# A change to a kernel

A Trainium2 kernel in Tile for eight cores. Each change is traced through the code before it is run; then its result is given, and at the end why.

## The inputs

From the reference program:

~~~python
kernel_name = 'mk_recurrent_d1_jaxref_r4_dbd21a'
_drawn_inputs = setup_float32
def setup_float32(seed: int=0):
    np.random.seed(seed)
    _w = jnp.asarray
    def _L0_attn_setup():
        import jax, jax.numpy as jnp
        import numpy as np
        K_FACTOR = 0.5
        key = jax.random.key(0)
        k1, k2, k3, k4 = jax.random.split(key, 4)
        B, S, H, I = (1, 512, 1024, 2752)
        x = jax.random.normal(k1, (B, S, H), dtype=jnp.float32)
        w_gate = jax.random.normal(k2, (I, H), dtype=jnp.float32) * 0.02
        w_up = jax.random.normal(k3, (I, H), dtype=jnp.float32) * 0.02
        w_down = jax.random.normal(k4, (H, I), dtype=jnp.float32) * 0.02
        return {'x': x, 'w_gate': w_gate, 'w_up': w_up, 'w_down': w_down}
    _L0_attn_in = _L0_attn_setup()
    def _L0_ffn_setup():
        import jax, jax.numpy as jnp
        import numpy as np
        D = 1024
        F = 2752
        B, S = (4, 512)
        key = jax.random.key(0)
        k_x, k_g, k_u, k_d = jax.random.split(key, 4)
        scale = 0.02
        return {'x': jax.random.normal(k_x, (B, S, D), dtype=jnp.float32), 'W_gate': jax.random.normal(k_g, (F, D), dtype=jnp.float32) * scale, 'W_up': jax.random.normal(k_u, (F, D), dtype=jnp.float32) * scale, 'W_down': jax.random.normal(k_d, (D, F), dtype=jnp.float32) * scale}
    _L0_ffn_in = _L0_ffn_setup()
    _d = {'L0_attn_x': _L0_attn_in['x'], 'L0_attn_w_gate': _L0_attn_in['w_gate'], 'L0_attn_w_up': _L0_attn_in['w_up'], 'L0_attn_w_down': _L0_attn_in['w_down'], 'L0_ffn_W_gate': _L0_ffn_in['W_gate'], 'L0_ffn_W_up': _L0_ffn_in['W_up'], 'L0_ffn_W_down': _L0_ffn_in['W_down']}
    _x0 = _d['L0_attn_x']
    _d['L0_attn_x'] = jax.random.normal(jax.random.fold_in(jax.random.key(0), 1), (4, 512, 1024), dtype=_x0.dtype)
    del _x0
    return _d
def setup_float32(seed=0):
    import zlib
    import numpy as np
    out = dict(_drawn_inputs(seed))
    spreads = {}
    factors = {}
    for name, (base, spread) in spreads.items():
        noise = np.random.default_rng([zlib.crc32(name.encode()), seed]).standard_normal(out[name].shape)
        drawn = base * np.exp(spread * noise) if base else spread * noise
        out[name] = jnp.asarray(drawn.astype(out[name].dtype))
    for name, factor in factors.items():
        out[name] = (out[name] * factor).astype(out[name].dtype)
    return out
def setup_inputs():
    return {k: jnp.asarray(v).astype(jnp.bfloat16) for k, v in setup_float32(0).items()}
~~~

## The kernel

This version passes the check below.

~~~python
from concourse import mybir
from concourse.masks import make_identity
F32 = mybir.dt.float32
BF = mybir.dt.bfloat16
F16 = mybir.dt.float16
U16 = mybir.dt.uint16
A = mybir.AluOpType
AF = mybir.ActivationFunctionType
ALL = ("core_a", "core_b", "hbm")
D = 1024
I = 2752
KEEP = I - I // 2
NB = 22
CUT2 = ((0, 1408), (1408, 1344))
CUT3 = ((0, 512), (512, 896), (1408, 1344))
def cuts(m):
    return CUT3 if m == 0 else CUT2
def col_groups(n):
    return [(a, min(512, n - a)) for a in range(0, n, 512)]
ROUNDS = ((0, 0, D), (1, 0, 512), (1, 512, 256), (1, 768, 256))
RG = [list(range(8))]
def input_shard_spec():
    return {
        "L0_attn_x": (("core_a", "core_b"), "hbm", None),
        "L0_attn_w_gate": (None, ALL),
        "L0_attn_w_up": (None, ALL),
        "L0_ffn_W_gate": (None, ALL),
        "L0_ffn_W_up": (None, ALL),
        "L0_attn_w_down": (ALL, None),
        "L0_ffn_W_down": (ALL, None),
    }
def kernel(tc, ins, outs):
    nc = tc.nc
    x = ins["L0_attn_x"]
    out = outs[0]
    mats = ["L0_attn_w_gate", "L0_attn_w_up", "L0_ffn_W_gate", "L0_ffn_W_up", "L0_ffn_W_down", "L0_attn_w_down"]
    with (
        tc.sbuf_pool(name="sb", bufs=1) as sb,
        tc.psum_pool(name="ps", bufs=1) as ps,
    ):
        ident = sb.tile([128, 128], BF, name="ident")
        make_identity(nc, ident[:])
        eps = sb.tile([128, 1], F32, name="eps")
        nc.vector.memset(eps[:], 1e-5)
        nat = {}
        send = {}
        send_a = sb.tile([128, 4 * NB * 128], BF, name="send_a", tag="sendA", bufs=1)
        slots = {}
        last_evac = {}
        SYNC = mybir.DependencyInfo(mybir.DependencyClass.Sync, mybir.DependencyReason.DATA)
        def load(m, j, after=None):
            t = sb.tile([128, 11 * 128], BF, name=f"nat{m}_{j}", tag="nat", bufs=4)
            nat[m, j] = t
            w = ins[mats[m]]
            off, n = cuts(m)[j]
            if m >= 4:
                dmas = [nc.sync.dma_start(out=t[:, 0:n], in_=w[:, off:off + n])]
            else:
                v = t[:].rearrange("p (b d) -> p b d", d=128)
                nb_ = n // 128
                dmas = [nc.sync.dma_start(
                    out=v[:, 0:nb_, :], in_=w[off:off + nb_ * 128, :].rearrange("(b p) d -> p b d", p=128))]
                if n % 128:
                    dmas.append(nc.sync.dma_start(out=v[0:64, nb_, :], in_=w[off + nb_ * 128:off + n, :]))
            if after is not None:
                for d_ in dmas:
                    tc.add_manual_dep(d_.ins, last_evac[after].ins.name, SYNC, reason="load order")
        def transposes(m, j):
            if m not in send:
                if m < 4:
                    send[m] = send_a[:, m * NB * 128:(m + 1) * NB * 128]
                else:
                    send[m] = sb.tile([128, NB * 128], BF, name=f"send{m}")[:]
                    nc.gpsimd.memset(send[m][64:128, 21 * 128:22 * 128], 0.0)
            s_, t_ = send[m], nat[m, j]
            off, wid = cuts(m)[j]
            blk0, nblk = off // 128, (wid + 127) // 128
            step = 4 if m == 0 else 8
            for q, b in enumerate(range(0, nblk, step)):
                n = min(step, nblk - b)
                p = ps.tile([128, 1024], BF, name="tp", tag="tp", bufs=2)
                full = n
                for k in range(n):
                    gb = blk0 + b + k
                    if gb < 21:
                        nc.tensor.transpose(p[:, k * 128:(k + 1) * 128], t_[:, (b + k) * 128:(b + k + 1) * 128], ident[:])
                    elif m < 4:
                        nc.tensor.transpose(p[:, k * 128:k * 128 + 64], t_[0:64, (b + k) * 128:(b + k + 1) * 128], ident[0:64, 0:64])
                        full = n - 1
                    else:
                        nc.tensor.transpose(p[0:64, k * 128:(k + 1) * 128], t_[:, (b + k) * 128:(b + k) * 128 + 64], ident[:])
                        full = n - 1
                c0 = (blk0 + b) * 128
                w = full * 128 + (64 if full < n and m < 4 else 0)
                cp = nc.scalar.copy if (q % 2 == 1 and m == 0) else nc.vector.tensor_copy
                last_evac[m, j] = cp(s_[:, c0:c0 + w], p[:, 0:w])
                if full < n and m >= 4:
                    last_evac[m, j] = nc.vector.tensor_copy(s_[0:64, 21 * 128:22 * 128], p[0:64, full * 128:n * 128])
            if 2 <= m < 5:
                load(m + 1, j, after=(m, j))
        def width(m, j):
            return cuts(m)[j][1] if m < 4 else 1408
        def slot_tile(m, j):
            slots[m, j] = sb.tile([128, 8, width(m, j)], BF, name=f"slot{m}_{j}", tag="slot", bufs=4)[:]
        def send_piece(cc, k, sem):
            off, w = cuts(k[0])[k[1]][0], width(*k)
            inc = cc.remote_dma_broadcast_einops(
                slots[k], send[k[0]][:, off:off + w], remote_sem=sem, repeat="R p f -> S p R f")
            cc.wait_inc(sem, inc, acquire=[slots[k]])
        def gather(k):
            slot_tile(*k)
            with tc.collective(replica_groups=RG, shared_outs=[slots[k]], sems=1) as cc:
                send_piece(cc, k, cc.sems[0])
        xs = sb.tile([128, 2, D], BF, name="xs")
        xnT = sb.tile([128, 8, 256], BF, name="xnT")
        hT = sb.tile([128, NB, 256], BF, name="hT")
        hTa = sb.tile([128, NB, 256], BF, name="hTa")
        sk = sb.tile([128, 4 * I], BF, name="sk", tag="sk", bufs=1)
        s = [sk[:, t * I:(t + 1) * I] for t in range(2)]
        key = [sk[:, (2 + t) * I:(3 + t) * I].bitcast(F16) for t in range(2)]
        kb = [key[t].bitcast(U16) for t in range(2)]
        load(0, 0)
        for t in range(2):
            nc.sync.dma_start(out=xs[:, t, :], in_=x[0, t * 128:(t + 1) * 128, :])
        load(0, 1)
        hflat = hTa[:].rearrange("p a b -> p (a b)")
        dump = [hflat[:, t * 2816:t * 2816 + I] for t in range(2)]
        cand = sb.tile([128, 1], F32, name="cand")
        cnt = sb.tile([128, 1], F32, name="cnt")
        stp = sb.tile([128, 1], F32, name="stp")
        nb = sb.tile([128, 1], F32, name="nb")
        sm = sb.tile([128, 1], F32, name="sm")
        sg1 = sb.tile([128, 1], F32, name="sg1")
        thr = sb.tile([128, 2], F32, name="thr")
        half = sb.tile([128, 1], F32, name="half")
        nc.vector.memset(cand[:], 16384.0)
        nc.vector.memset(nb[:], 0.5 - 16384.0)
        nc.vector.memset(half[:], 0.5)
        its = iter(range(15))
        def search_iter():
            it = next(its, None)
            if it is None:
                return
            step = 8192.0 / (1 << it)
            nc.vector.tensor_scalar(dump[0], kb[0], cand[:], None, A.is_ge, A.add, accum_out=cnt[:])
            nc.scalar.activation(dump[1], kb[1], AF.Sign, bias=nb[:], accum_out=sm[:])
            nc.scalar.activation(sg1[:], sm[:], AF.Sign, bias=half[:])
            if it < 14:
                nc.vector.tensor_scalar(stp[:], cnt[:], float(KEEP), 2 * step, A.is_ge, A.mult)
                nc.vector.scalar_tensor_tensor(cand[:], stp[:], -step, cand[:], A.add, A.add)
                nc.scalar.activation(nb[:], sg1[:], AF.Identity, bias=nb[:], scale=-step)
            else:
                nc.vector.tensor_scalar(stp[:], cnt[:], float(KEEP), -1.0, A.is_ge, A.add)
                nc.vector.tensor_tensor(thr[:, 0:1], stp[:], cand[:], A.add)
                nc.vector.tensor_scalar(stp[:], sg1[:], 0.0, -0.5, A.is_gt, A.add)
                nc.vector.tensor_tensor(thr[:, 1:2], stp[:], nb[:], A.subtract)
        st = [sb.tile([128, 2, 6], F32, name=f"st{t}") for t in range(2)]
        mv = [sb.tile([128, 2], F32, name=f"mv{t}") for t in range(2)]
        rs = [sb.tile([128, 1], F32, name=f"rs{t}") for t in range(2)]
        xn = [sb.tile([128, D], BF, name=f"xn{t}") for t in range(2)]
        def ln_stats(t, j):
            nc.vector.bn_stats(st[t][:, j, :], xs[:, t, j * 512:(j + 1) * 512])
            if j == 1:
                nc.vector.bn_aggr(mv[t][:], st[t][:].rearrange("p a b -> p (a b)"))
                nc.scalar.activation(rs[t][:], mv[t][:, 1:2], AF.Sqrt, bias=eps[:])
        def ln_apply(t):
            nc.vector.reciprocal(rs[t][:], rs[t][:])
            nc.vector.tensor_scalar(xn[t][:], xs[:, t, :], mv[t][:, 0:1], rs[t][:], A.subtract, A.mult)
        xp = {}
        def x_transposes(t):
            xp[t] = ps.tile([128, 8, 128], BF, name="tpx", tag="tp", bufs=2)
            for c in range(8):
                nc.tensor.transpose(xp[t][:, c, :], xn[t][:, c * 128:(c + 1) * 128], ident[:])
        def x_evac(t):
            nc.vector.tensor_copy(xnT[:, :, t * 128:(t + 1) * 128], xp[t][:])
        def warm(n):
            p = ps.tile([128, 512], F32, name="warm", tag="mm", bufs=6)
            for i in range(n):
                nc.tensor.matmul(p[:, 0:128], lhsT=ident[:], rhs=ident[:], start=True, stop=True)
        def hidden(m, j, mid, at=3):
            off = cuts(m)[j][0]
            gs = [(g, t) for g in col_groups(cuts(m)[j][1]) for t in range(2)]
            for i, ((g0, gn), t) in enumerate(gs):
                if i == at:
                    mid()
                p = ps.tile([128, 512], F32, name="mm", tag="mm", bufs=6)
                for c in range(8):
                    nc.tensor.matmul(p[:, 0:gn], lhsT=xnT[:, c, t * 128:(t + 1) * 128],
                                     rhs=slots[m, j][:, c, g0:g0 + gn], start=(c == 0), stop=(c == 7))
                o = off + g0
                if m == 0:
                    nc.scalar.activation(s[t][:, o:o + gn], p[:, 0:gn], AF.Silu)
                    nc.scalar.activation(key[t][:, o:o + gn], p[:, 0:gn], AF.Silu)
                    ku = kb[t][:, o:o + gn]
                    nc.vector.tensor_scalar(ku, ku, 0x7FFF, None, A.bitwise_and)
                else:
                    nc.vector.tensor_tensor(s[t][:, o:o + gn], p[:, 0:gn], s[t][:, o:o + gn], A.mult)
                    search_iter()
        def ffn(m, j, mid):
            for i, b in enumerate(range(0, 11, 2)):
                if i == 3:
                    mid()
                gb = b + 11 * j
                p = ps.tile([128, 512], F32, name="mm", tag="mm", bufs=6)
                n = min(2, 11 - b)
                rows = 64 if gb == NB - 1 else 128
                for q in range(n):
                    for c in range(8):
                        nc.tensor.matmul(p[0:rows, q * 256:(q + 1) * 256],
                                         lhsT=slots[m, j][:, c, (b + q) * 128:(b + q) * 128 + rows],
                                         rhs=xnT[:, c, :], start=(c == 0), stop=(c == 7))
                hv = hT[0:rows, gb:gb + n, :].rearrange("p a b -> p (a b)")
                if m == 2:
                    nc.scalar.activation(hv, p[0:rows, 0:n * 256], AF.Silu)
                    search_iter()
                else:
                    nc.vector.tensor_tensor(hv, p[0:rows, 0:n * 256], hv, A.mult)
        def mask_transposes():
            for t in range(2):
                for q in range(0, NB, 8):
                    n = min(8, NB - q)
                    c0, c1 = q * 128, min(I, (q + n) * 128)
                    nc.vector.scalar_tensor_tensor(s[t][:, c0:c1], kb[t][:, c0:c1], thr[:, t:t + 1], s[t][:, c0:c1], A.is_ge, A.mult)
                    p = ps.tile([128, 8, 128], BF, name="tph", tag="tp", bufs=2)
                    for b in range(q, q + n):
                        w = 64 if b == 21 else 128
                        nc.tensor.transpose(p[0:w, b - q, :], s[t][:, b * 128:b * 128 + w], ident[:])
                    nf = n if q + n < NB else n - 1
                    nc.vector.tensor_copy(hTa[:, q:q + nf, t * 128:(t + 1) * 128], p[:, 0:nf, :])
                    if nf < n:
                        nc.vector.tensor_copy(hTa[0:64, 21, t * 128:(t + 1) * 128], p[0:64, nf, :])
        def nop():
            pass
        E = mybir.EngineType
        with tc.manual_schedule(engines={E.PE}):
            first = sb.tile([128, 8 * 1408], BF, name="slot0_0", tag="slot", bufs=4)
            slots[0, 0] = first[:, 0:4096].rearrange("p (r f) -> p r f", r=8)
            slots[0, 1] = first[:, 4096:8 * 1408].rearrange("p (r f) -> p r f", r=8)
            for k in [(0, 2), (1, 0), (1, 1)]:
                slot_tile(*k)
            keys = [(0, 0), (0, 1), (0, 2), (1, 0), (1, 1)]
            with tc.collective(replica_groups=RG, shared_outs=[first[:]] + [slots[k] for k in keys[2:]], sems=5) as cc:
                with tc.manual_schedule(engines={E.PE, E.DVE, E.Activation}):
                    warm(10)
                    transposes(0, 0)
                    send_piece(cc, (0, 0), cc.sems[0])
                    warm(18)
                    ln_stats(0, 0)
                    ln_stats(0, 1)
                    ln_stats(1, 0)
                    ln_apply(0)
                    transposes(0, 1)
                    send_piece(cc, (0, 1), cc.sems[1])
                    x_transposes(0)
                    ln_stats(1, 1)
                    x_evac(0)
                    ln_apply(1)
                    warm(6)
                    x_transposes(1)
                    x_evac(1)
                load(0, 2, after=(0, 1))
                load(1, 0, after=(0, 1))
                hidden(0, 0, nop)
                hidden(0, 1, lambda: transposes(0, 2))
                load(1, 1, after=(0, 2))
                send_piece(cc, (0, 2), cc.sems[2])
                transposes(1, 0)
                load(2, 0, after=(1, 0))
                send_piece(cc, (1, 0), cc.sems[3])
                hidden(0, 2, lambda: transposes(1, 1))
                load(2, 1, after=(1, 1))
                send_piece(cc, (1, 1), cc.sems[4])
            transposes(2, 0)
            hidden(1, 0, nop)
            gather((2, 0))
            transposes(2, 1)
            hidden(1, 1, lambda: transposes(3, 0))
            gather((2, 1))
            transposes(3, 1)
            ffn(2, 0, lambda: transposes(4, 0))
            gather((3, 0))
            ffn(2, 1, lambda: transposes(4, 1))
            gather((3, 1))
            transposes(5, 0)
            ffn(3, 0, lambda: transposes(5, 1))
            gather((4, 0))
            ffn(3, 1, nop)
            gather((4, 1))
            gather((5, 0))
            gather((5, 1))
            mask_transposes()
            g = sb.tile([128, 2, D], F32, name="g")
            o16 = sb.tile([128, 2, D], BF, name="o16")
            ov = out[:, :, :].rearrange("a b d -> (a b) d").rearrange("(r t p) d -> t p r d", t=2, p=128)
            def dview(m, k):
                return slots[m, k // 11].rearrange("p r (b d) -> p r b d", d=128)[:, :, k % 11, :]
            def down(m, h, t, cs, wn):
                p = ps.tile([128, 512], F32, name="mm", tag="mm", bufs=6)
                for k in range(NB):
                    kr = 64 if k == 21 else 128
                    nc.tensor.matmul(p[:, 0:wn], lhsT=h[0:kr, k, t * 128:(t + 1) * 128],
                                     rhs=dview(m, k)[0:kr, cs // 128:(cs + wn) // 128, :], start=(k == 0), stop=(k == NB - 1))
                return p
            def ffn_down(t, cs, wn):
                p = down(4, hT, t, cs, wn)
                nc.scalar.activation(g[:, t, cs:cs + wn], p[:, 0:wn], AF.Silu)
            def attn_down(t, cs, wn):
                p = down(5, hTa, t, cs, wn)
                hs = slice(cs, cs + wn)
                nc.vector.tensor_tensor(g[:, t, hs], p[:, 0:wn], g[:, t, hs], A.mult)
                nc.vector.tensor_tensor(o16[:, t, hs], g[:, t, hs], xs[:, t, hs], A.add)
            recvs = {}
            def ship(cc, k):
                t, c0, wid = ROUNDS[k]
                recv = recvs[k]
                inc = cc.remote_dma_broadcast_einops(recv, o16[:, t, c0:c0 + wid], remote_sem=cc.sems[k], repeat="R p f -> S p R f")
                cc.wait_inc(cc.sems[k], inc, acquire=[recv])
                nc.sync.dma_start(out=ov[t][:, :, c0:c0 + wid], in_=recv)
            ffn_down(0, 0, 512)
            ffn_down(0, 512, 512)
            land = [sb.tile([128, 4 * I], BF, name="land0", tag="sk", bufs=1),
                    sb.tile([128, 4 * NB * 128], BF, name="land1", tag="sendA", bufs=1)]
            used = [0, 0]
            for k, (t, c0, wid) in enumerate(ROUNDS):
                u = used[t]
                used[t] += 8 * wid
                recvs[k] = land[t][:, u:u + 8 * wid].rearrange("p (r f) -> p r f", r=8)
            with tc.collective(replica_groups=RG, shared_outs=[land[0][:], land[1][:]], sems=len(ROUNDS)) as cc:
                attn_down(0, 0, 512)
                attn_down(0, 512, 512)
                ship(cc, 0)
                ffn_down(1, 0, 512)
                attn_down(1, 0, 512)
                ship(cc, 1)
                ffn_down(1, 512, 512)
                attn_down(1, 512, 256)
                ship(cc, 2)
                attn_down(1, 768, 256)
                ship(cc, 3)
~~~

## The check

Each version is built for the chip and then run in the instruction-level simulator with its race detector on. The run must end, and the outputs must be finite and agree with the reference within bounds. A version can fail by a data race, a semaphore race, a deadlock, NaN or inf, wrong values, a read of memory that it has not written, or a refusal by the build. The simulator fills memory that was never written with NaN and refuses most reads of bytes that still belong to an earlier tile. Tile gives a tile its slot at its first write; tiles of one tag take their slots in the order in which the code first writes them, while other ready work may be reordered; a deadlock over slots is found when the kernel is built. The race detector takes semaphore waits and drains, with what follows from them, as order. Queue order serves between TensorE's matmuls and transposes, except in the row-tile case below; on another engine it does not order a compute instruction's write after an earlier compute instruction's read, whatever the distance. It also counts as data races, when nothing orders them, two engines on one PSUM bank and 32-partition quadrant, reads included; two matmuls from different row tiles of one tiling mode into one bank and quadrant; and two Pool instructions in which different Q7 cores both read or both write the same 16 partitions, the cores being counted from each operand's start partition. A wait on an engine's compute instruction covers its earlier compute instructions. Most reads of SBUF or PSUM bytes last written under another tensor's name are refused, padding included.

## Change 1, to the kernel above

~~~diff
--- before.py
+++ after.py
@@ -1,3 +1,4 @@
+import concourse.bass as bass
 from concourse import mybir
 from concourse.masks import make_identity
 F32 = mybir.dt.float32
@@ -6,34 +7,34 @@
 U16 = mybir.dt.uint16
 A = mybir.AluOpType
 AF = mybir.ActivationFunctionType
+E = mybir.EngineType
 ALL = ("core_a", "core_b", "hbm")
 D = 1024
 I = 2752
+W = I // 8
 KEEP = I - I // 2
 NB = 22
-CUT2 = ((0, 1408), (1408, 1344))
-CUT3 = ((0, 512), (512, 896), (1408, 1344))
-def cuts(m):
-    return CUT3 if m == 0 else CUT2
-def col_groups(n):
-    return [(a, min(512, n - a)) for a in range(0, n, 512)]
+NP = NB * 128
+Q = I // 4
+WIN = W - 32
+LAST = Q - 32
+PIECES = {
+    0: ((0, 64), (64, 64), (128, 64), (192, 64), (256, 88)),
+    1: ((0, 128), (128, 128), (256, 88)),
+}
+CHUNKS = ((0, 8), (8, 8), (16, 6))
 ROUNDS = ((0, 0, D), (1, 0, 512), (1, 512, 256), (1, 768, 256))
 RG = [list(range(8))]
+MATS = ["L0_attn_w_gate", "L0_attn_w_up", "L0_ffn_W_gate", "L0_ffn_W_up", "L0_ffn_W_down", "L0_attn_w_down"]
 def input_shard_spec():
-    return {
-        "L0_attn_x": (("core_a", "core_b"), "hbm", None),
-        "L0_attn_w_gate": (None, ALL),
-        "L0_attn_w_up": (None, ALL),
-        "L0_ffn_W_gate": (None, ALL),
-        "L0_ffn_W_up": (None, ALL),
-        "L0_attn_w_down": (ALL, None),
-        "L0_ffn_W_down": (ALL, None),
-    }
+    spec = {name: (ALL, None) for name in MATS if "W_gate" not in name and "W_up" not in name}
+    spec["L0_attn_x"] = (("core_a", "core_b"), "hbm", None)
+    return spec
 def kernel(tc, ins, outs):
     nc = tc.nc
     x = ins["L0_attn_x"]
     out = outs[0]
-    mats = ["L0_attn_w_gate", "L0_attn_w_up", "L0_ffn_W_gate", "L0_ffn_W_up", "L0_ffn_W_down", "L0_attn_w_down"]
+    SYNC = mybir.DependencyInfo(mybir.DependencyClass.Sync, mybir.DependencyReason.DATA)
     with (
         tc.sbuf_pool(name="sb", bufs=1) as sb,
         tc.psum_pool(name="ps", bufs=1) as ps,
@@ -42,89 +43,111 @@
         make_identity(nc, ident[:])
         eps = sb.tile([128, 1], F32, name="eps")
         nc.vector.memset(eps[:], 1e-5)
-        nat = {}
-        send = {}
-        send_a = sb.tile([128, 4 * NB * 128], BF, name="send_a", tag="sendA", bufs=1)
-        slots = {}
-        last_evac = {}
-        SYNC = mybir.DependencyInfo(mybir.DependencyClass.Sync, mybir.DependencyReason.DATA)
-        def load(m, j, after=None):
-            t = sb.tile([128, 11 * 128], BF, name=f"nat{m}_{j}", tag="nat", bufs=4)
-            nat[m, j] = t
-            w = ins[mats[m]]
-            off, n = cuts(m)[j]
-            if m >= 4:
-                dmas = [nc.sync.dma_start(out=t[:, 0:n], in_=w[:, off:off + n])]
-            else:
-                v = t[:].rearrange("p (b d) -> p b d", d=128)
-                nb_ = n // 128
-                dmas = [nc.sync.dma_start(
-                    out=v[:, 0:nb_, :], in_=w[off:off + nb_ * 128, :].rearrange("(b p) d -> p b d", p=128))]
-                if n % 128:
-                    dmas.append(nc.sync.dma_start(out=v[0:64, nb_, :], in_=w[off + nb_ * 128:off + n, :]))
-            if after is not None:
-                for d_ in dmas:
-                    tc.add_manual_dep(d_.ins, last_evac[after].ins.name, SYNC, reason="load order")
-        def transposes(m, j):
-            if m not in send:
-                if m < 4:
-                    send[m] = send_a[:, m * NB * 128:(m + 1) * NB * 128]
-                else:
-                    send[m] = sb.tile([128, NB * 128], BF, name=f"send{m}")[:]
-                    nc.gpsimd.memset(send[m][64:128, 21 * 128:22 * 128], 0.0)
-            s_, t_ = send[m], nat[m, j]
-            off, wid = cuts(m)[j]
-            blk0, nblk = off // 128, (wid + 127) // 128
-            step = 4 if m == 0 else 8
-            for q, b in enumerate(range(0, nblk, step)):
-                n = min(step, nblk - b)
-                p = ps.tile([128, 1024], BF, name="tp", tag="tp", bufs=2)
-                full = n
-                for k in range(n):
-                    gb = blk0 + b + k
-                    if gb < 21:
-                        nc.tensor.transpose(p[:, k * 128:(k + 1) * 128], t_[:, (b + k) * 128:(b + k + 1) * 128], ident[:])
-                    elif m < 4:
-                        nc.tensor.transpose(p[:, k * 128:k * 128 + 64], t_[0:64, (b + k) * 128:(b + k + 1) * 128], ident[0:64, 0:64])
-                        full = n - 1
-                    else:
-                        nc.tensor.transpose(p[0:64, k * 128:(k + 1) * 128], t_[:, (b + k) * 128:(b + k) * 128 + 64], ident[:])
-                        full = n - 1
-                c0 = (blk0 + b) * 128
-                w = full * 128 + (64 if full < n and m < 4 else 0)
-                cp = nc.scalar.copy if (q % 2 == 1 and m == 0) else nc.vector.tensor_copy
-                last_evac[m, j] = cp(s_[:, c0:c0 + w], p[:, 0:w])
-                if full < n and m >= 4:
-                    last_evac[m, j] = nc.vector.tensor_copy(s_[0:64, 21 * 128:22 * 128], p[0:64, full * 128:n * 128])
-            if 2 <= m < 5:
-                load(m + 1, j, after=(m, j))
-        def width(m, j):
-            return cuts(m)[j][1] if m < 4 else 1408
-        def slot_tile(m, j):
-            slots[m, j] = sb.tile([128, 8, width(m, j)], BF, name=f"slot{m}_{j}", tag="slot", bufs=4)[:]
-        def send_piece(cc, k, sem):
-            off, w = cuts(k[0])[k[1]][0], width(*k)
-            inc = cc.remote_dma_broadcast_einops(
-                slots[k], send[k[0]][:, off:off + w], remote_sem=sem, repeat="R p f -> S p R f")
-            cc.wait_inc(sem, inc, acquire=[slots[k]])
-        def gather(k):
-            slot_tile(*k)
-            with tc.collective(replica_groups=RG, shared_outs=[slots[k]], sems=1) as cc:
-                send_piece(cc, k, cc.sems[0])
+        uniq = sb.tile([128, 1], F32, name="uniq")
         xs = sb.tile([128, 2, D], BF, name="xs")
         xnT = sb.tile([128, 8, 256], BF, name="xnT")
         hT = sb.tile([128, NB, 256], BF, name="hT")
         hTa = sb.tile([128, NB, 256], BF, name="hTa")
-        sk = sb.tile([128, 4 * I], BF, name="sk", tag="sk", bufs=1)
-        s = [sk[:, t * I:(t + 1) * I] for t in range(2)]
-        key = [sk[:, (2 + t) * I:(3 + t) * I].bitcast(F16) for t in range(2)]
+        sk = sb.tile([128, 4 * NP], BF, name="sk", tag="sk", bufs=1)
+        s = [sk[:, t * NP:(t + 1) * NP] for t in range(2)]
+        key = [sk[:, (2 + t) * NP:(3 + t) * NP].bitcast(F16) for t in range(2)]
         kb = [key[t].bitcast(U16) for t in range(2)]
-        load(0, 0)
-        for t in range(2):
-            nc.sync.dma_start(out=xs[:, t, :], in_=x[0, t * 128:(t + 1) * 128, :])
-        load(0, 1)
+        send_a = sb.tile([128, 2 * I + 6 * D], BF, name="send_a", tag="sendA", bufs=1)
+        send_d = [sb.tile([128, NB * 128], BF, name=f"send_d{i}") for i in range(2)]
+        nat = {}
+        slots = {}
+        last_tr = {}
+        def by_rank(ap):
+            return ap.rearrange("p (r f) -> p r f", r=8)
+        def load_rows(m, a0, a1, engines=(nc.sync,), after=None):
+            if m not in nat:
+                nat[m] = sb.tile([128, 12 * 256], BF, name=f"nat{m}", tag="nat", bufs=2)
+            w = ins[MATS[m]]
+            for b in range(4):
+                eng = engines[b * len(engines) // 4]
+                part = nat[m][32 * b:32 * b + 32, :]
+                cols = slice(256 * b, 256 * b + 256)
+                if m == 5:
+                    d_ = [eng.dma_start(out=part[:, 0:4 * Q].rearrange("i (a r k) -> i a r k", a=4, r=2)[:, :, r, :],
+                                        in_=w[:, W * (4 * r + b):W * (4 * r + b + 1)].rearrange("(a i) k -> i a k", i=32))
+                          for r in range(2)]
+                elif m == 4:
+                    d_ = [eng.dma_start(out=part[:, 0:4 * Q].rearrange("i (a k) -> i a k", a=4),
+                                        in_=w[:, Q * b:Q * b + Q].rearrange("(a i) k -> i a k", i=32))]
+                elif m >= 2:
+                    wv = w[:, :].rearrange("(b k) d -> k b d", b=4)
+                    d_ = []
+                    for j in range(a0, a1):
+                        o = part[:, j * D:(j + 1) * D].rearrange("i (b d) -> i b d", b=4)
+                        d_.append(eng.dma_start(out=o, in_=wv[bass.ds(offs[j], 32), :, cols]))
+                else:
+                    v = part.rearrange("i (a d) -> i a d", a=12)
+                    n = min(a1, 10)
+                    d_ = [eng.dma_start(out=v[:, a0:n, :], in_=w[32 * a0:32 * n, cols].rearrange("(a i) d -> i a d", i=32))]
+                    if a1 == 11:
+                        d_.append(eng.dma_start(out=v[:, 10, :], in_=w[WIN:W, cols]))
+                if after is not None:
+                    for q in d_:
+                        tc.add_manual_dep(q.ins, last_tr[after].ins.name, SYNC, reason="load order")
+        def send_ap(m, i):
+            if m >= 4:
+                k0, n = CHUNKS[i]
+                return send_d[m - 4][:, k0 * 128:(k0 + n) * 128]
+            if m >= 2:
+                o = 2 * I + ((m - 2) * 3 + i) * D
+                return send_a[:, o:o + D]
+            off, w = PIECES[m][i]
+            return send_a[:, m * I + off * 8:m * I + (off + w) * 8]
+        def turn(m, i):
+            if m == 5:
+                k0, n = CHUNKS[i]
+                iv = nat[m][:, 0:4 * Q].rearrange("p (a r k) -> p r a k", a=4, r=2)
+                ov = send_d[1][:].rearrange("p (c r a d) -> p r a c d", r=2, a=4, d=32)
+                c0, c1 = k0 // 2, min((k0 + n) // 2, 10)
+                for r in range(2):
+                    last_tr[m, i] = nc.vector.transpose(
+                        ov[:, r, :, c0:c1, :], iv[:, r, :, 32 * c0:32 * c1].rearrange("p a (c i) -> p a c i", i=32))
+                    if i == 2:
+                        last_tr[m, i] = nc.vector.transpose(ov[:, r, :, 10, :], iv[:, r, :, WIN:W])
+                return
+            if m == 4:
+                k0, n = CHUNKS[i]
+                iv = nat[m][:, 0:4 * Q].rearrange("p (a k) -> p a k", a=4)
+                ov = send_d[0][:].rearrange("p (c a d) -> p a c d", a=4, d=32)
+                nf = n if i < 2 else n - 1
+                last_tr[m, i] = nc.vector.transpose(
+                    ov[:, :, k0:k0 + nf, :], iv[:, :, 32 * k0:32 * (k0 + nf)].rearrange("p a (c i) -> p a c i", i=32))
+                if i == 2:
+                    nc.vector.transpose(ov[:, :, 21, :], iv[:, :, LAST:Q])
+                    tail = send_d[0][:, 21 * 128:22 * 128]
+                    last_tr[m, i] = nc.vector.tensor_scalar(tail, tail, uniq[:], None, A.mult)
+                return
+            if m >= 2:
+                sv = send_ap(m, i).rearrange("p (c b i) -> p b c i", c=8, b=4)
+                nv = nat[m][:, i * D:(i + 1) * D].rearrange("p (b c d) -> p b c d", b=4, c=8)
+                last_tr[m, i] = nc.vector.transpose(sv, nv)
+                return
+            off, w = PIECES[m][i]
+            sv = send_ap(m, i).rearrange("p (c f) -> p c f", c=8)
+            nv = nat[m][:].rearrange("p (a c d) -> p a c d", a=12, d=32)
+            nfull = w // 32
+            a0 = off // 32
+            last_tr[m, i] = nc.vector.transpose(sv[:, :, 0:32 * nfull].rearrange("p c (a i) -> p a c i", i=32), nv[:, a0:a0 + nfull])
+            if w % 32:
+                last_tr[m, i] = nc.vector.transpose(sv[:, :, w - 32:w], nv[:, 10])
+        def slot_tile(name):
+            return sb.tile([128, 8 * D], BF, name=name, tag="slot", bufs=6)
+        def width(m, i):
+            return CHUNKS[i][1] * 128 if m >= 4 else D
+        def send_piece(cc, k, sem):
+            inc = cc.remote_dma_broadcast_einops(slots[k], send_ap(*k), remote_sem=sem, repeat="R p f -> S p R f")
+            cc.wait_inc(sem, inc, acquire=[slots[k]])
+        def gather(m, i):
+            slots[m, i] = by_rank(slot_tile(f"slot{m}_{i}")[:, 0:8 * width(m, i)])
+            with tc.collective(replica_groups=RG, shared_outs=[slots[m, i]], sems=1) as cc:
+                send_piece(cc, (m, i), cc.sems[0])
         hflat = hTa[:].rearrange("p a b -> p (a b)")
-        dump = [hflat[:, t * 2816:t * 2816 + I] for t in range(2)]
+        dump = [hflat[:, t * NP:(t + 1) * NP] for t in range(2)]
         cand = sb.tile([128, 1], F32, name="cand")
         cnt = sb.tile([128, 1], F32, name="cnt")
         stp = sb.tile([128, 1], F32, name="stp")
@@ -133,10 +156,16 @@
         sg1 = sb.tile([128, 1], F32, name="sg1")
         thr = sb.tile([128, 2], F32, name="thr")
         half = sb.tile([128, 1], F32, name="half")
-        nc.vector.memset(cand[:], 16384.0)
-        nc.vector.memset(nb[:], 0.5 - 16384.0)
-        nc.vector.memset(half[:], 0.5)
         its = iter(range(15))
+        def constants():
+            nc.vector.memset(cand[:], 16384.0)
+            nc.vector.memset(nb[:], 0.5 - 16384.0)
+            nc.vector.memset(half[:], 0.5 + NP - I)
+            for v in s + kb:
+                nc.gpsimd.memset(v[:, 10 * 256:NP].rearrange("p (r i) -> p r i", i=32)[:, :, 0:8], 0)
+            nc.vector.memset(uniq[:], 1.0)
+            for b in range(4):
+                nc.vector.memset(uniq[32 * b:32 * b + 16, :], 0.0)
         def search_iter():
             it = next(its, None)
             if it is None:
@@ -157,174 +186,217 @@
         st = [sb.tile([128, 2, 6], F32, name=f"st{t}") for t in range(2)]
         mv = [sb.tile([128, 2], F32, name=f"mv{t}") for t in range(2)]
         rs = [sb.tile([128, 1], F32, name=f"rs{t}") for t in range(2)]
-        xn = [sb.tile([128, D], BF, name=f"xn{t}") for t in range(2)]
-        def ln_stats(t, j):
-            nc.vector.bn_stats(st[t][:, j, :], xs[:, t, j * 512:(j + 1) * 512])
-            if j == 1:
-                nc.vector.bn_aggr(mv[t][:], st[t][:].rearrange("p a b -> p (a b)"))
-                nc.scalar.activation(rs[t][:], mv[t][:, 1:2], AF.Sqrt, bias=eps[:])
+        xn = [sb.tile([128, D], BF, name=f"xn{t}", tag="xn", bufs=2) for t in range(2)]
+        def ln_stats(t):
+            for j in range(2):
+                nc.vector.bn_stats(st[t][:, j, :], xs[:, t, j * 512:(j + 1) * 512])
+            nc.vector.bn_aggr(mv[t][:], st[t][:].rearrange("p a b -> p (a b)"))
+            nc.scalar.activation(rs[t][:], mv[t][:, 1:2], AF.Sqrt, bias=eps[:])
         def ln_apply(t):
             nc.vector.reciprocal(rs[t][:], rs[t][:])
-            nc.vector.tensor_scalar(xn[t][:], xs[:, t, :], mv[t][:, 0:1], rs[t][:], A.subtract, A.mult)
-        xp = {}
+            nc.vector.tensor_scalar(xn[t][:].rearrange("p (c b d) -> p b c d", b=4, d=32),
+                                    xs[:, t, :].rearrange("p (b c d) -> p b c d", b=4, d=32),
+                                    mv[t][:, 0:1], rs[t][:], A.subtract, A.mult)
         def x_transposes(t):
-            xp[t] = ps.tile([128, 8, 128], BF, name="tpx", tag="tp", bufs=2)
+            p = ps.tile([128, 8, 128], BF, name="tpx", tag="tp", bufs=2)
             for c in range(8):
-                nc.tensor.transpose(xp[t][:, c, :], xn[t][:, c * 128:(c + 1) * 128], ident[:])
-        def x_evac(t):
-            nc.vector.tensor_copy(xnT[:, :, t * 128:(t + 1) * 128], xp[t][:])
+                nc.tensor.transpose(p[:, c, :], xn[t][:, c * 128:(c + 1) * 128], ident[:])
+            dst = xnT[:, :, t * 128:(t + 1) * 128]
+            if t == 0:
+                nc.scalar.copy(dst.bitcast(F32), p[:].bitcast(F32))
+            else:
+                nc.vector.tensor_copy(dst, p[:])
         def warm(n):
             p = ps.tile([128, 512], F32, name="warm", tag="mm", bufs=6)
             for i in range(n):
                 nc.tensor.matmul(p[:, 0:128], lhsT=ident[:], rhs=ident[:], start=True, stop=True)
-        def hidden(m, j, mid, at=3):
-            off = cuts(m)[j][0]
-            gs = [(g, t) for g in col_groups(cuts(m)[j][1]) for t in range(2)]
-            for i, ((g0, gn), t) in enumerate(gs):
-                if i == at:
-                    mid()
+        def nop():
+            pass
+        def hidden(m, i, mid=nop):
+            off, w = PIECES[m][i]
+            sv = slots[m, i].rearrange("p r (c f) -> p r c f", c=8)
+            per = 512 // w
+            for r0 in range(0, 8, per):
+                r1 = min(8, r0 + per)
+                n = (r1 - r0) * w
+                for t in range(2):
+                    p = ps.tile([128, 512], F32, name="mm", tag="mm", bufs=6)
+                    for c in range(8):
+                        if c == 4 and r0 == 0 and t == 0:
+                            mid()
+                        nc.tensor.matmul(p[:, 0:n], lhsT=xnT[:, c, t * 128:(t + 1) * 128],
+                                         rhs=sv[:, r0:r1, c, :], start=(c == 0), stop=(c == 7))
+                    pv = p[:, 0:n].rearrange("p (r f) -> p r f", f=w)
+                    nf = w // 32
+                    def parts(ap):
+                        v = ap.rearrange("p (c r i) -> p r c i", r=8, i=32)
+                        yield v[:, r0:r1, off // 32:off // 32 + nf, :], pv[:, :, 0:32 * nf].rearrange("p r (c i) -> p r c i", i=32)
+                        if w % 32:
+                            yield v[:, r0:r1, 10, 8:32], pv[:, :, 32 * nf:w]
+                    if m == 0:
+                        for o, v in parts(s[t]):
+                            nc.scalar.activation(o, v, AF.Silu)
+                        for o, v in parts(key[t]):
+                            nc.scalar.activation(o, v, AF.Silu)
+                    else:
+                        for o, v in parts(s[t]):
+                            nc.vector.tensor_tensor(o, v, o, A.mult)
+                        search_iter()
+        def magnitudes():
+            for t in range(2):
+                nc.vector.tensor_scalar(kb[t], kb[t], 0x7FFF, None, A.bitwise_and)
+        def ffn(m, i, mid=None):
+            k0, n = CHUNKS[i]
+            for q in range(0, n, 2):
                 p = ps.tile([128, 512], F32, name="mm", tag="mm", bufs=6)
-                for c in range(8):
-                    nc.tensor.matmul(p[:, 0:gn], lhsT=xnT[:, c, t * 128:(t + 1) * 128],
-                                     rhs=slots[m, j][:, c, g0:g0 + gn], start=(c == 0), stop=(c == 7))
-                o = off + g0
-                if m == 0:
-                    nc.scalar.activation(s[t][:, o:o + gn], p[:, 0:gn], AF.Silu)
-                    nc.scalar.activation(key[t][:, o:o + gn], p[:, 0:gn], AF.Silu)
-                    ku = kb[t][:, o:o + gn]
-                    nc.vector.tensor_scalar(ku, ku, 0x7FFF, None, A.bitwise_and)
-                else:
-                    nc.vector.tensor_tensor(s[t][:, o:o + gn], p[:, 0:gn], s[t][:, o:o + gn], A.mult)
-                    search_iter()
-        def ffn(m, j, mid):
-            for i, b in enumerate(range(0, 11, 2)):
-                if i == 3:
-                    mid()
-                gb = b + 11 * j
-                p = ps.tile([128, 512], F32, name="mm", tag="mm", bufs=6)
-                n = min(2, 11 - b)
-                rows = 64 if gb == NB - 1 else 128
-                for q in range(n):
+                for r in range(2):
                     for c in range(8):
-                        nc.tensor.matmul(p[0:rows, q * 256:(q + 1) * 256],
-                                         lhsT=slots[m, j][:, c, (b + q) * 128:(b + q) * 128 + rows],
+                        nc.tensor.matmul(p[:, r * 256:(r + 1) * 256], lhsT=slots[m, i][:, q + r, c * 128:(c + 1) * 128],
                                          rhs=xnT[:, c, :], start=(c == 0), stop=(c == 7))
-                hv = hT[0:rows, gb:gb + n, :].rearrange("p a b -> p (a b)")
+                hv = hT[:, k0 + q:k0 + q + 2, :].rearrange("p a b -> p (a b)")
                 if m == 2:
-                    nc.scalar.activation(hv, p[0:rows, 0:n * 256], AF.Silu)
+                    nc.scalar.activation(hv, p[:], AF.Silu)
                     search_iter()
                 else:
-                    nc.vector.tensor_tensor(hv, p[0:rows, 0:n * 256], hv, A.mult)
-        def mask_transposes():
-            for t in range(2):
-                for q in range(0, NB, 8):
-                    n = min(8, NB - q)
-                    c0, c1 = q * 128, min(I, (q + n) * 128)
+                    nc.vector.tensor_tensor(hv, p[:], hv, A.mult)
+                    if mid is not None:
+                        mid()
+        cuts = iter([(t, q) for t in range(2) for q in range(0, NB, 8)])
+        def mask_group():
+            nxt = next(cuts, None)
+            if nxt is None:
+                return
+            t, q = nxt
+            n = min(8, NB - q)
+            if q == 0:
+                for c0, c1 in ((0, NP // 2), (NP // 2, NP)):
                     nc.vector.scalar_tensor_tensor(s[t][:, c0:c1], kb[t][:, c0:c1], thr[:, t:t + 1], s[t][:, c0:c1], A.is_ge, A.mult)
-                    p = ps.tile([128, 8, 128], BF, name="tph", tag="tp", bufs=2)
-                    for b in range(q, q + n):
-                        w = 64 if b == 21 else 128
-                        nc.tensor.transpose(p[0:w, b - q, :], s[t][:, b * 128:b * 128 + w], ident[:])
-                    nf = n if q + n < NB else n - 1
-                    nc.vector.tensor_copy(hTa[:, q:q + nf, t * 128:(t + 1) * 128], p[:, 0:nf, :])
-                    if nf < n:
-                        nc.vector.tensor_copy(hTa[0:64, 21, t * 128:(t + 1) * 128], p[0:64, nf, :])
-        def nop():
-            pass
-        E = mybir.EngineType
+            p = ps.tile([128, 8, 128], BF, name="tph", tag="tp", bufs=2)
+            for k in range(q, q + n):
+                nc.tensor.transpose(p[:, k - q, :], s[t][:, k * 128:(k + 1) * 128], ident[:])
+            nc.vector.tensor_copy(hTa[:, q:q + n, t * 128:(t + 1) * 128], p[:, 0:n, :])
         with tc.manual_schedule(engines={E.PE}):
-            first = sb.tile([128, 8 * 1408], BF, name="slot0_0", tag="slot", bufs=4)
-            slots[0, 0] = first[:, 0:4096].rearrange("p (r f) -> p r f", r=8)
-            slots[0, 1] = first[:, 4096:8 * 1408].rearrange("p (r f) -> p r f", r=8)
-            for k in [(0, 2), (1, 0), (1, 1)]:
-                slot_tile(*k)
-            keys = [(0, 0), (0, 1), (0, 2), (1, 0), (1, 1)]
-            with tc.collective(replica_groups=RG, shared_outs=[first[:]] + [slots[k] for k in keys[2:]], sems=5) as cc:
+            first = [slot_tile(f"first{u}") for u in range(6)]
+            for i in range(5):
+                slots[0, i] = by_rank(first[i // 2][:, 4096 * (i % 2):4096 * (i % 2) + 64 * PIECES[0][i][1]])
+            for i in range(3):
+                slots[1, i] = by_rank(first[3 + i][:, 0:64 * PIECES[1][i][1]])
+            load_rows(0, 0, 2, engines=(nc.sync, nc.scalar))
+            nc.sync.dma_start(out=xs[:, 0, :], in_=x[0, 0:128, :])
+            nc.scalar.dma_start(out=xs[:, 1, :], in_=x[0, 128:256, :])
+            load_rows(0, 2, 4)
+            with tc.collective(replica_groups=RG, shared_outs=[u[:] for u in first], sems=8) as cc:
                 with tc.manual_schedule(engines={E.PE, E.DVE, E.Activation}):
+                    warm(36)
+                    turn(0, 0)
+                    send_piece(cc, (0, 0), cc.sems[0])
+                    load_rows(0, 4, 6, after=(0, 0))
+                    load_rows(0, 6, 11, after=(0, 0))
+                    ln_stats(0)
+                    turn(0, 1)
+                    send_piece(cc, (0, 1), cc.sems[1])
+                    ln_apply(0)
+                    x_transposes(0)
                     warm(10)
-                    transposes(0, 0)
-                    send_piece(cc, (0, 0), cc.sems[0])
-                    warm(18)
-                    ln_stats(0, 0)
-                    ln_stats(0, 1)
-                    ln_stats(1, 0)
-                    ln_apply(0)
-                    transposes(0, 1)
-                    send_piece(cc, (0, 1), cc.sems[1])
-                    x_transposes(0)
-                    ln_stats(1, 1)
-                    x_evac(0)
+                    ln_stats(1)
+                    turn(0, 2)
+                    send_piece(cc, (0, 2), cc.sems[2])
                     ln_apply(1)
-                    warm(6)
-                    x_transposes(1)
-                    x_evac(1)
-                load(0, 2, after=(0, 1))
-                load(1, 0, after=(0, 1))
-                hidden(0, 0, nop)
-                hidden(0, 1, lambda: transposes(0, 2))
-                load(1, 1, after=(0, 2))
-                send_piece(cc, (0, 2), cc.sems[2])
-                transposes(1, 0)
-                load(2, 0, after=(1, 0))
-                send_piece(cc, (1, 0), cc.sems[3])
-                hidden(0, 2, lambda: transposes(1, 1))
-                load(2, 1, after=(1, 1))
-                send_piece(cc, (1, 1), cc.sems[4])
-            transposes(2, 0)
-            hidden(1, 0, nop)
-            gather((2, 0))
-            transposes(2, 1)
-            hidden(1, 1, lambda: transposes(3, 0))
-            gather((2, 1))
-            transposes(3, 1)
-            ffn(2, 0, lambda: transposes(4, 0))
-            gather((3, 0))
-            ffn(2, 1, lambda: transposes(4, 1))
-            gather((3, 1))
-            transposes(5, 0)
-            ffn(3, 0, lambda: transposes(5, 1))
-            gather((4, 0))
-            ffn(3, 1, nop)
-            gather((4, 1))
-            gather((5, 0))
-            gather((5, 1))
-            mask_transposes()
-            g = sb.tile([128, 2, D], F32, name="g")
-            o16 = sb.tile([128, 2, D], BF, name="o16")
+                    constants()
+                load_rows(1, 0, 11, after=(0, 2))
+                hidden(0, 0, lambda: x_transposes(1))
+                turn(0, 3)
+                send_piece(cc, (0, 3), cc.sems[3])
+                turn(0, 4)
+                send_piece(cc, (0, 4), cc.sems[4])
+                hidden(0, 1)
+                turn(1, 0)
+                send_piece(cc, (1, 0), cc.sems[5])
+                turn(1, 1)
+                send_piece(cc, (1, 1), cc.sems[6])
+                turn(1, 2)
+                hidden(0, 2)
+                send_piece(cc, (1, 2), cc.sems[7])
+                hidden(0, 3)
+                hidden(0, 4)
+                magnitudes()
+            pid = nc.sync.partition_id()
+            p6 = pid % 6
+            offs = [32 * pid, 32 * pid + 256, nc.s_assert_within(32 * p6 - 16 * (p6 // 5) + 512, 512, LAST)]
+            load_rows(2, 0, 3)
+            load_rows(3, 0, 3)
+            hidden(1, 0)
+            turn(2, 0)
+            gather(2, 0)
+            hidden(1, 1)
+            turn(2, 1)
+            gather(2, 1)
+            turn(2, 2)
+            hidden(1, 2)
+            gather(2, 2)
+            turn(3, 0)
+            turn(3, 1)
+            turn(3, 2)
+            load_rows(4, 0, 4)
+            load_rows(5, 0, 4)
+            ffn(2, 0)
+            gather(3, 0)
+            ffn(2, 1)
+            gather(3, 1)
+            ffn(2, 2)
+            gather(3, 2)
+            turn(4, 0)
+            turn(4, 1)
+            turn(4, 2)
+            ffn(3, 0)
+            gather(4, 0)
+            turn(5, 0)
+            turn(5, 1)
+            turn(5, 2)
+            ffn(3, 1)
+            gather(4, 1)
+            ffn(3, 2, mask_group)
+            gather(4, 2)
+            gather(5, 0)
+            gather(5, 1)
+            gather(5, 2)
+            for _ in range(6):
+                mask_group()
+            g = {}
+            o16 = [sb.tile([128, D], BF, name=f"o16_{t}", tag="xn", bufs=2) for t in range(2)]
             ov = out[:, :, :].rearrange("a b d -> (a b) d").rearrange("(r t p) d -> t p r d", t=2, p=128)
-            def dview(m, k):
-                return slots[m, k // 11].rearrange("p r (b d) -> p r b d", d=128)[:, :, k % 11, :]
             def down(m, h, t, cs, wn):
                 p = ps.tile([128, 512], F32, name="mm", tag="mm", bufs=6)
                 for k in range(NB):
-                    kr = 64 if k == 21 else 128
-                    nc.tensor.matmul(p[:, 0:wn], lhsT=h[0:kr, k, t * 128:(t + 1) * 128],
-                                     rhs=dview(m, k)[0:kr, cs // 128:(cs + wn) // 128, :], start=(k == 0), stop=(k == NB - 1))
+                    j = k // 8
+                    wv = slots[m, j].rearrange("p r (b d) -> p r b d", d=128)[:, cs // 128:(cs + wn) // 128, k - 8 * j, :]
+                    nc.tensor.matmul(p[:, 0:wn], lhsT=h[:, k, t * 128:(t + 1) * 128], rhs=wv, start=(k == 0), stop=(k == NB - 1))
                 return p
             def ffn_down(t, cs, wn):
                 p = down(4, hT, t, cs, wn)
-                nc.scalar.activation(g[:, t, cs:cs + wn], p[:, 0:wn], AF.Silu)
+                g[t, cs] = sb.tile([128, 512], F32, name=f"g{t}_{cs}", tag="g", bufs=3)
+                nc.scalar.activation(g[t, cs][:, 0:wn], p[:, 0:wn], AF.Silu)
             def attn_down(t, cs, wn):
                 p = down(5, hTa, t, cs, wn)
                 hs = slice(cs, cs + wn)
-                nc.vector.tensor_tensor(g[:, t, hs], p[:, 0:wn], g[:, t, hs], A.mult)
-                nc.vector.tensor_tensor(o16[:, t, hs], g[:, t, hs], xs[:, t, hs], A.add)
+                gv = g[t, cs // 512 * 512][:, cs % 512:cs % 512 + wn]
+                nc.vector.tensor_tensor(gv, p[:, 0:wn], gv, A.mult)
+                nc.vector.tensor_tensor(o16[t][:, hs], gv, xs[:, t, hs], A.add)
             recvs = {}
             def ship(cc, k):
                 t, c0, wid = ROUNDS[k]
                 recv = recvs[k]
-                inc = cc.remote_dma_broadcast_einops(recv, o16[:, t, c0:c0 + wid], remote_sem=cc.sems[k], repeat="R p f -> S p R f")
+                inc = cc.remote_dma_broadcast_einops(recv, o16[t][:, c0:c0 + wid], remote_sem=cc.sems[k], repeat="R p f -> S p R f")
                 cc.wait_inc(cc.sems[k], inc, acquire=[recv])
                 nc.sync.dma_start(out=ov[t][:, :, c0:c0 + wid], in_=recv)
             ffn_down(0, 0, 512)
             ffn_down(0, 512, 512)
-            land = [sb.tile([128, 4 * I], BF, name="land0", tag="sk", bufs=1),
-                    sb.tile([128, 4 * NB * 128], BF, name="land1", tag="sendA", bufs=1)]
+            land = [sb.tile([128, 4 * NP], BF, name="land0", tag="sk", bufs=1),
+                    sb.tile([128, 2 * I + 6 * D], BF, name="land1", tag="sendA", bufs=1)]
             used = [0, 0]
             for k, (t, c0, wid) in enumerate(ROUNDS):
-                u = used[t]
+                recvs[k] = by_rank(land[t][:, used[t]:used[t] + 8 * wid])
                 used[t] += 8 * wid
-                recvs[k] = land[t][:, u:u + 8 * wid].rearrange("p (r f) -> p r f", r=8)
             with tc.collective(replica_groups=RG, shared_outs=[land[0][:], land[1][:]], sems=len(ROUNDS)) as cc:
                 attn_down(0, 0, 512)
                 attn_down(0, 512, 512)
~~~

### Trace

1. Hunks in order.
   - Header: adds `bass`, W=344, NP=2816, Q=688, WIN=312, LAST=656, PIECES and CHUNKS.
   - Spec: the attn gate and up become row shards [344,1024], the downs [128,2752], and the ffn gate and up are replicated.
   - Tiles: `sk`, `send_a` and `send_d` are resized; `nat` has 2 buffers, `slot` 6.
   - `load_rows` and `turn`: DVE 32×32 transposes replace the PE ones.
   - `constants`: pads, `half` and `uniq`.
   - LayerNorm: permuted `xn`, and a ScalarE fp32-view evacuation.
   - `hidden`, `ffn` and `mask_group`: new column order.
   - Schedule: eight semaphores, and `partition_id` offsets.
   - Tail: `g` in 3 buffers, `o16` in tag `xn`, new `down` view.

2. Spec. The filter is case-sensitive: "L0_attn_w_gate" does not contain "W_gate", so it stays sharded. `w[32*a0:32*n, cols]` up to row 320 and `w[WIN:W]` = 312..343 both fit 344 rows.

3. Contraction order for m=0. The load gives nat[32b+i, a, d] = w[32a+i, 256b+d] for a=0..9. `turn` gives send[32b+d, c, 32a+i] = w[32a+i, 256b+32c+d]. So partition 32b+d of chunk c holds feature 256b+32c+d. `ln_apply` writes `"p (c b d) -> p b c d"` from `"(b c d)"`, so after the transposes xnT chunk c holds the same feature. They match.

4. Tail piece (256,88). nfull=2 fills columns 0..63 from a=8,9; `sv[:, :, w-32:w]` fills 56..87 from rows 312..343. Column 56 is row 312, so the overlap rewrites equal values. `hidden` takes columns 64..87 into `[..., 10, 8:32]`. For w=88, `per`=5: n=440, then 264; for w=64 one trip of 512; for w=128 two of 512. All are within one bank.

5. Is every byte of `s` and `key` written? Columns are c·256+r·32+i. c=0..9 are full, c=10 has i=8..31, and i=0..7 come from the four GpSimd memsets over `v[:, 10 * 256:NP]`, which name the same tile. Full. The memsets all start at partition 0, so each Q7 core keeps its own 16 partitions.

6. Does padding spoil the count? There are 64 pads with key 0. For t=0, `is_ge` is false on them, since cand stays at least 1. For t=1, Sign gives −1 each, and `half` = 0.5+64 restores 2·ge−2752+0.5. Search calls: 12 in `hidden(1,*)` and 11 in `ffn(2,*)`, against 15 needed; `thr` is written before `mask_group`.

7. Attention down. hTa chunk k=2c+rr, partition 32b+i is rank 4rr+b, row 32c+i. `turn(5)` puts w[32a+i, W(4r+b)+32c+j] at partition 32b+j, chunk 2c+r, column 32a+i. Same order. Window c=10 has j=0..7 duplicate rows, but the matching hTa rows are zero because `s` is zero there.

8. FFN offsets. Ranks 0..7 give 0..224, then 256..480. The third is 512, 544, 576, 608, 640, and for p6=5, 512+160−16=656. Ranks 6 and 7 repeat p6=0,1, and `ffn` reads only ranks 0..5 of that piece. Chunk 21 covers 656..687, of which 656..671 repeat chunk 20. `uniq` zeroes j=0..15 in each quadrant of the down tail, so no unit counts twice. `turn(4)` reads up to 32·21=672, then `iv[:, :, LAST:Q]`. All 22 chunks are written. The registers are made on `nc.sync`, and these loads use the default `(nc.sync,)`. How the expressions lower is not printed.

9. The new ScalarE copy: `nc.scalar.copy(dst.bitcast(F32), p[:].bitcast(F32))`. Pairs of finite bf16 seen as fp32 are finite; the inner runs are even and aligned. An fp32-to-fp32 copy keeps normal bits. The Trainium skill's PSUM page permits ScalarE reads of any dtype at element alignment, so the view is legal.

10. Operand ranks. `parts` yields three free dims (r, c, i) for ACTIVATE and tensor_tensor; the transposes use (a, c, i) or (b, c, i). The Trainium skill's vector-engine page gives DVE transpose as independent 32×32 blocks, and every innermost run here is 32.

11. SBUF, bytes per partition: ident 256, xs 4096, xnT 4096, hT and hTa 22528, sk 22528, send_a 23296, send_d 11264, nat 12288, slot 98304, xn 4096, g 6144; sum 208896. Small tiles add 164, giving 209060. The Trainium skill's SBUF page leaves about 208 KiB, a margin of about 3800. Even 128 bytes for each of sixteen small tiles stays within it.

12. Slots. first0..first5 fill six. slots[0,0..4] end at 4096, 8192, 4096, 8192, 5632 in first0..first2; slots[1,*] take first3..first5. slot2_* reuse first0..2 after `hidden(0,4)`, slot3_* reuse first3..5 after `hidden(1,2)`, slot4_* follow `ffn(2,*)`, and slot5_* follow `ffn(3,*)`. Each predecessor's last reader comes earlier in PE order, so no cycle. nat2 replaces nat0 after `turn(0, 4)`, nat4 follows `turn(2, 2)`, and nat5 follows `turn(3, 2)`.

13. First collective. Eight pieces use `cc.sems[0]` to `[7]`, each once with its own wait. `load_rows(0, 4, 6, after=(0, 0))` depends on a turn that needs only blocks 0..1, so the added edge closes no loop. In `turn(0, 2)`, DVE waits for that load, which sits behind an earlier DVE instruction. No cycle.

14. PSUM. `x_transposes(1)` runs inside an open group of `hidden(0,0)`, but in tag `tp`, another bank, and before the first t=1 matmul. In `ffn`, the second `start` in a bank comes after the first group's stop; by the Trainium skill's PSUM page it clears bits, not data. Six plus two banks make eight.

15. Tail. g slots: (0,0), (0,512), (1,0), then (1,512) reuses the first after `attn_down(0, 0, 512)`. cs=768 maps to g[1,512][256:512]. o16 replaces xn after the x transposes. Each landing tile needs 8192 columns, of 11264 and 11648. `mask_group` has six groups; three run in `ffn(3, 2, mask_group)`, the rest after it, and surplus calls return.

16. Weighing: no printed line yields a fault. The riskiest new access is the register-offset load `wv[bass.ds(offs[j], 32), :, cols]`; its top window is 656..687, closed by `nc.s_assert_within(..., 512, LAST)`. Residual risk lies in lowering that expression and in the SBUF margin. The forecast is a pass.

Verdict before the run: it passes the check (chance of passing: 80 in 100).

### Result

The version passed the check.

## Why change 1 passed

A near version was refused by the build:

~~~text
AssertionError: matmul: the stationary operand (lhsT) lowers to [[1024, 128], [256, 4], [1, 32]], which must be a [K, M] pattern with exactly one free dimension (got 3 dims including the partition dim); slice or rearrange lhsT so its free dims merge (the compiler back end: "RHS AP can only have one free dimension")
~~~

From that version to this one (the hunks that bear on the fault; 8 others are left out):

~~~diff
--- before.py
+++ after.py
@@ -145,5 +161,7 @@
             nc.vector.memset(cand[:], 16384.0)
             nc.vector.memset(nb[:], 0.5 - 16384.0)
-            nc.vector.memset(half[:], 0.5)
+            nc.vector.memset(half[:], 0.5 + NP - I)
+            for v in s + kb:
+                nc.gpsimd.memset(v[:, 10 * 256:NP].rearrange("p (r i) -> p r i", i=32)[:, :, 0:8], 0)
             nc.vector.memset(uniq[:], 1.0)
             for b in range(4):
@@ -177,10 +195,11 @@
         def ln_apply(t):
             nc.vector.reciprocal(rs[t][:], rs[t][:])
-            nc.vector.tensor_scalar(xn[t][:], xs[:, t, :], mv[t][:, 0:1], rs[t][:], A.subtract, A.mult)
+            nc.vector.tensor_scalar(xn[t][:].rearrange("p (c b d) -> p b c d", b=4, d=32),
+                                    xs[:, t, :].rearrange("p (b c d) -> p b c d", b=4, d=32),
+                                    mv[t][:, 0:1], rs[t][:], A.subtract, A.mult)
         def x_transposes(t):
-            xv = xn[t][:].rearrange("p (b c d) -> p c b d", b=4, d=32)
             p = ps.tile([128, 8, 128], BF, name="tpx", tag="tp", bufs=2)
             for c in range(8):
-                nc.tensor.transpose(p[:, c, :], xv[:, c], ident[:])
+                nc.tensor.transpose(p[:, c, :], xn[t][:, c * 128:(c + 1) * 128], ident[:])
             dst = xnT[:, :, t * 128:(t + 1) * 128]
             if t == 0:
@@ -209,13 +228,22 @@
                                          rhs=sv[:, r0:r1, c, :], start=(c == 0), stop=(c == 7))
                     pv = p[:, 0:n].rearrange("p (r f) -> p r f", f=w)
-                    def cut(ap):
-                        return by_rank(ap)[:, r0:r1, off:off + w]
+                    nf = w // 32
+                    def parts(ap):
+                        v = ap.rearrange("p (c r i) -> p r c i", r=8, i=32)
+                        yield v[:, r0:r1, off // 32:off // 32 + nf, :], pv[:, :, 0:32 * nf].rearrange("p r (c i) -> p r c i", i=32)
+                        if w % 32:
+                            yield v[:, r0:r1, 10, 8:32], pv[:, :, 32 * nf:w]
                     if m == 0:
-                        nc.scalar.activation(cut(s[t]), pv, AF.Silu)
-                        nc.scalar.activation(cut(key[t]), pv, AF.Silu)
-                        nc.vector.tensor_scalar(cut(kb[t]), cut(kb[t]), 0x7FFF, None, A.bitwise_and)
+                        for o, v in parts(s[t]):
+                            nc.scalar.activation(o, v, AF.Silu)
+                        for o, v in parts(key[t]):
+                            nc.scalar.activation(o, v, AF.Silu)
                     else:
-                        nc.vector.tensor_tensor(cut(s[t]), pv, cut(s[t]), A.mult)
+                        for o, v in parts(s[t]):
+                            nc.vector.tensor_tensor(o, v, o, A.mult)
                         search_iter()
+        def magnitudes():
+            for t in range(2):
+                nc.vector.tensor_scalar(kb[t], kb[t], 0x7FFF, None, A.bitwise_and)
         def ffn(m, i, mid=None):
             k0, n = CHUNKS[i]
@@ -242,11 +270,9 @@
             n = min(8, NB - q)
             if q == 0:
-                for c0, c1 in ((0, I // 2), (I // 2, I)):
+                for c0, c1 in ((0, NP // 2), (NP // 2, NP)):
                     nc.vector.scalar_tensor_tensor(s[t][:, c0:c1], kb[t][:, c0:c1], thr[:, t:t + 1], s[t][:, c0:c1], A.is_ge, A.mult)
-            sv = s[t].rearrange("p (b f) -> p b f", b=4)
             p = ps.tile([128, 8, 128], BF, name="tph", tag="tp", bufs=2)
             for k in range(q, q + n):
-                f0 = min(32 * k, LAST)
-                nc.tensor.transpose(p[:, k - q, :], sv[:, :, f0:f0 + 32], ident[:])
+                nc.tensor.transpose(p[:, k - q, :], s[t][:, k * 128:(k + 1) * 128], ident[:])
             nc.vector.tensor_copy(hTa[:, q:q + n, t * 128:(t + 1) * 128], p[:, 0:n, :])
         with tc.manual_schedule(engines={E.PE}):
~~~

The tightest rule is the one the near version's message states: lhsT must have exactly one free dimension. The Trainium skill's TensorE page gives a transpose as `in.T @ identity`, so the transposed data is the stationary operand.

The pattern `[[1024, 128], [256, 4], [1, 32]]` fits the near version's `xv[:, c]`: `xn` rows hold 1024 elements, and b steps by 256, c being fixed. Its second likely offender, not run because the first stopped the build, is `sv[:, :, f0:f0 + 32]` in `mask_group`: four blocks 688 apart, each 32 wide.

This version permutes when writing instead. `ln_apply` writes `xn` through `"p (c b d) -> p b c d"`, so PE reads the dense `xn[t][:, c * 128:(c + 1) * 128]`. `parts` stores `s` as `"p (c r i) -> p r c i"`, so `mask_group` reads the dense `s[t][:, k * 128:(k + 1) * 128]`. Matmul moving operands such as `sv[:, r0:r1, c, :]` keep several free dims and passed.

The cost is 64 pad columns in each of `s` and `key`, columns 10·256+32r to +7. They are zeroed in `constants`, and `half` gains 64.

On a chip. No chip run of this version is shown, and a pass in the simulator leaves that open.

The trace in hindsight. The forecast was right. No step applied the one-free-dimension rule to lhsT; step 10 covers only ACTIVATE, tensor_tensor and DVE transposes. Steps 3, 6 and 7 support the values.

Step 1: "`send_d` are resized" is false. Each of its two tiles has `NB * 128` columns, as the old `send{m}` tiles had.

Step 7: "row 32c+i" and "W(4r+b)+32c+j" fail at c=10. They give 320+i and 320+j, up to 351 in a 344-row shard; the code's `WIN:W` and `10, 8:32` give 312+i and 312+j.

Step 10: "`parts` yields three free dims" is false for its second yield, which has two (r, i). "The transposes use (a, c, i) or (b, c, i)" is false for the tail transposes into `sv[:, :, w - 32:w]`, `ov[:, r, :, 10, :]` and `ov[:, :, 21, :]`, which also have two.

Steps 8 and 9 rested on unprinted lowering of the register offset and on the ScalarE copy keeping bits. In the simulator, the pass shows that the register offset lowers to the right rows and that the copy leaves the outputs within the bounds; it does not show that the copy keeps every bit. It also shows that the tiles of step 11 fit.

To carry over. When a layout change reorders data that PE transposes, check that each lhsT slice still merges to one free dimension; if not, the permutation belongs in the instruction that writes the tile, as in `ln_apply` and `parts`.
